# A change to a kernel

A Trainium2 kernel in raw Bass. Each change is traced through the code before it is run; then its result is given, and at the end why.

## The inputs

From the reference program:

~~~python
kernel_name = 'mk_flamingo_gated_d1_seqx_r4_ca9f71'
~~~

The reference program's inputs, by name, type and shape:

~~~text
x: float32 [4, 512, 256]
ctx_512: float32 [4, 1601, 128]
g_xattn: float32 [1]
g_ffn: float32 [1]
L0_xattn_Wk: float32 [256, 256]
L0_xattn_bk: float32 [256]
L0_xattn_Wq: float32 [256, 256]
L0_xattn_bq: float32 [256]
L0_xattn_Wv: float32 [256, 256]
L0_xattn_bv: float32 [256]
L0_xattn_Wck: float32 [128, 256]
L0_xattn_bck: float32 [256]
L0_xattn_Wcq: float32 [256, 256]
L0_xattn_bcq: float32 [256]
L0_xattn_Wcv: float32 [128, 256]
L0_xattn_bcv: float32 [256]
L0_xattn_Wp: float32 [256, 256]
L0_xattn_bp: float32 [256]
L0_ffn_sg: float32 [704, 256]
L0_ffn_su: float32 [704, 256]
L0_ffn_sd: float32 [256, 704]
L0_ffn_rg: float32 [7, 704, 256]
L0_ffn_ru: float32 [7, 704, 256]
L0_ffn_rd: float32 [7, 256, 704]
L0_ffn_wr: float32 [7, 256]
L0_ffn_rb: float32 [7]
~~~

## The kernel

This version passes the check below. Parts that the changes do not touch are left out, as marked.

~~~python
from contextlib import ExitStack
import numpy as np
import concourse.bass as bass
from concourse import mybir
F32 = mybir.dt.float32
BF16 = mybir.dt.bfloat16
U32 = mybir.dt.uint32
ACT = mybir.ActivationFunctionType
ALU = mybir.AluOpType
AX_X = mybir.AxisListType.X
P = 128
B, T, C = 4, 512, 256
TC, CC = 1601, 128
H, D = 16, 16
NB = 4
NU = B * H
TT = T // P
NT = B * TT
CT = -(-TC // P)
CTAIL = TC - (CT - 1) * P
VT = TT + CT
NE, I = 7, 704
# ... lines 23 to 29 left out
assert len(SHARED_CUTS) == IT == WHOLE + 1 and 2 * REST == P
WE = 4 * I + IT * C
NTOK = B * T
# ... lines 33 to 37 left out
SCALE = float(D) ** -0.5
EPS = 1e-5
LOW = -1e30
KROWS = 6 * D
MROWS = 2
VW = 32
CHUNK = 512
NCH = TC // CHUNK
TAIL = TC - NCH * CHUNK
MAX_PIECES = [("cross", qt, j) for qt in range(TT) for j in range(NCH)] + [("tail",), ("pair",), ("self", 2), ("self", 3)]
NMAX = len(MAX_PIECES)
X, Y = True, False
GROUPS = [[(X, 0, 0), (X, 1, 512)], [(X, 2, 0), (Y, 0, 512)], [(Y, 1, 0), (Y, 3, 384), (Y, 2, 512)],
          [(X, 3, 0), (X, 4, 512)], [(X, 5, 0), (X, 6, 512)], [(X, 7, 0), (X, 8, 512)],
          [(X, 9, 0), (X, 10, 512)], [(X, 11, 0), (X, 12, 512)]]
BUFFER = [0, 1, 2, 3, 4, 1, 5, 3]
BUF_AT = [0, 1024, 2048, 2816, 3840, 4864]
BUF_END = 5888
NG = len(GROUPS)
BATCHES = [[(X, 0), (X, 1), (X, 2), (Y, 0)], [(X, 3), (X, 4), (X, 5), (Y, 1)],
           [(X, 6), (X, 7), (X, 8), (Y, 2)], [(X, 9), (X, 10), (X, 11), (X, 12)]]
AFTER = [1, 4, 5, 7]
NPV = 2 * len(BATCHES)
def half_batch(i):
    batch, half = divmod(i, 2)
    out = []
    for cross, kt in BATCHES[batch]:
        first = 0 if cross else kt * P
        out.append((cross, kt, max(first, half * T // 2), (half + 1) * T // 2, first))
    if i == 2:
        out.append((Y, TT - 1, (TT - 1) * P, T, (TT - 1) * P))
    return [t for t in out if t[2] < t[3]]
MASKED = [(0, 1), (1, 2), (3, 2), (2, 2)]
# ... lines 71 to 78 stand in the diff
def schedule():
    out = []
    for g in range(NG):
        tiles = [("score", g, i) for i in range(len(GROUPS[g]))]
        out += tiles + [("max", 2 * g), ("values", g - 3)]
        if g == 4:
            out.append(("norm",))
        if g == 6:
            out.append(("rows",))
        out.append(("max", 2 * g + 1))
    return out
XN_BANK = [0, 1, 4, 5, 6, 4, 5, 6]
SCALE_LAG = 5
REST_AT = 6
OUTPUTS_AT = 10
# ... lines 94 to 100 stand in the diff
            step(i * heads + (h + 2), (h + 2) % NR, True, True, True)
    for u in range(heads * turns + 2, NU):
        step(u, u % NR, True, u + 1 < NU, u + 2 < NU)
FIRST_AHEAD = 16
AHEAD = 10
TURN_AHEAD = 4
PREP_CHUNKS = [(0, 401), (401, 801), (801, 1201), (1201, 1601)]
def width(cross, kt):
    return T if cross else T - kt * P
PE_ORDER = schedule()
def program(nc, a):
    ctx = ExitStack()
    with ctx:
        def sb(name, shape, dt=F32):
            return ctx.enter_context(nc.sbuf_tensor(name, shape, dt))
        def sem(name):
            return ctx.enter_context(nc.semaphore(name))
        q_parts = nc.dram_tensor("q_parts", (NU, D, 3, 2 * T), BF16, kind="Internal").ap()
        k_parts = nc.dram_tensor("k_parts", (NU, D, 3, T + TC), BF16, kind="Internal").ap()
        xn_rows = nc.dram_tensor("xn_rows", (NTOK, C), F32, kind="Internal").ap()
        ps = ctx.enter_context(nc.psum_tensor("ps", [P, 7, 512], F32))
        ps7 = ctx.enter_context(nc.psum_tensor("ps7", [P, 512], F32))
        x = sb("x", [P, NT, C])
# ... lines 124 to 131 stand in the diff
            end += n
        arena = sb("arena", [P, max(end, (NE + 1) * WE)])
        def region(part):
            return arena[:, place[part][0]:place[part][1]]
        v_all = region("values").rearrange("p (u t d) -> p u t d", u=NU, t=VT)
        big = region("big")
        ctxT = big
        identb = sb("identb", [P, P], BF16)
        maskq = sb("maskq", [P, 2 * P], BF16)
        ident = sb("ident", [P, P])
        masks = region("qst")[:, 0:2 * P]
        wq = region("wq").rearrange("p (w k c) -> p w k c", w=3, k=2)
        wck = region("wck")
        wv = region("wv").rearrange("p (k c) -> p k c", k=2)
        wcv = region("wcv")
        wp = sb("wp", [P, 2, C])
        bqk = sb("bqk", [P, 4, 2])
        bv = sb("bv", [P, 3, C])
        gates = sb("gates", [P, 2])
        tg = sb("tg", [P, 2])
        wr = sb("wr", [P, 2, NE])
        rb = sb("rb", [P, E8])
        desc = sb("desc", [P, E8])
        st = sb("st", [P, NT, 6])
        mv = sb("mv", [P, NT, 2])
        sd = sb("sd", [P, NT])
        rs = sb("rs", [P, NT])
# ... lines 159 to 167 stand in the diff
        mparts = sb("mparts", [P, 2, TT, MROWS], BF16)
        osb = work[:, 2 * T:3 * T]
        sums = sb("sums", [P, 2, TT, D + 1])
        rsum = sb("rsum", [P, 2, TT])
        yb = sb("yb", [P, 2, TT, D])
        router = sb("router", [P, 4 * NT * E8])
        lg, key, s1, s2 = [router[:, NT * E8 * i:NT * E8 * (i + 1)].rearrange("p (t e) -> p t e", t=NT)
                        for i in range(4)]
        wr_cols = yb.rearrange("p a b d -> p (a b d)")[:, 0:2 * VW].rearrange("p (k w) -> p k w", k=2)
        logit_rows = wp[:, :, :].rearrange("p k c -> p (k c)")
        took = key
        m1 = sb("m1", [P, NT])
        m2 = sb("m2", [P, NT])
# ... lines 181 to 188 left out
        def rt(*shape):
# ... lines 190 to 192 left out
            assert rt_end[0] <= NE * WE
            v = arena[:, o:o + n]
# ... lines 195 to 200 left out
        before, ones, slot_of, bounds, below, tile_no, tile_begin, token_no, spare_row = [
            rconst[:, c0:c1] for c0, c1 in ROUTE_AT]
# ... lines 203 to 221 left out
        empty = rt(NSLOT)
        result_at = rt(NSLOT)
        back = rt(NSLOT)
        weights = arena[:, 0:(NE + 1) * WE].rearrange("p (e w) -> p e w", e=NE + 1)
        wgus = weights[:, SHARED, 0:4 * I].rearrange("p (k i) -> p k i", k=2)
        wds = weights[:, SHARED, 4 * I:WE].rearrange("p (i c) -> p i c", i=IT)
        sg = shared[:, 0:2 * T].rearrange("p (b t) -> p b t", b=2)
        hT = [work[:, :].rearrange("p (i t) -> p i t", i=IT),
              shared[:, 2 * T:2 * T + IT * T].rearrange("p (i t) -> p i t", i=IT)]
        xg = wp
        yt = bv
        xgT = work[:, 0:4 * P].rearrange("p (b k t) -> p b k t", b=2, k=2)
        gate_s = work[:, 4 * P:4 * P + I].rearrange("p (c i) -> p c i", c=2)
# ... lines 235 to 241 stand in the diff
                 "shared_load routed_load route_load up_mm silu_done h_done down_mm acc_done gathered0 gathered1 turned xT_ready "
                 "up2_mm silu2_done h2_done h_turned hT_ready down2_mm y_ready scattered based routed").split()
        S = {n: sem(n) for n in names}
        scr = [S[f"scr{i}"] for i in range(NB)]
        stack = [S[f"stack{i}"] for i in range(NR)]
        sequence = [S["x_first"], S["seq1"], S["seq2"], S["seq3"]]
        gathered = [S["gathered0"], S["gathered1"]]
        block = ctx.enter_context(nc.Block())
        def sequences(b0, b1):
            return (x[:, b0 * TT:b1 * TT, :], a["x"][b0 * T:b1 * T].rearrange("(t p) c -> p t c", p=P))
        first_cols = PREP_CHUNKS[0][1]
        first_loads = [
            (wck, a["Wck"]), (wcv, a["Wcv"]), (ctxT[:, 0:first_cols], a["ctxT"][:, 0:first_cols]), (bqk[:, :, :], a["bqk"]),
        ]
        early_loads = [
            (bv[:, :, :], a["bvp"]), (ctxT[:, first_cols:TC], a["ctxT"][:, first_cols:TC]),
        ]
        weight_loads = [
            (ident[:, :], a["ident"]),
            (wq[:, 0], a["Wq"].rearrange("(k p) c -> p k c", p=P)),
            (wq[:, 1], a["Wcq"].rearrange("(k p) c -> p k c", p=P)),
            (wq[:, 2], a["Wk"].rearrange("(k p) c -> p k c", p=P)),
            (wv, a["Wv"].rearrange("(k p) c -> p k c", p=P)),
# ... lines 265 to 271 left out
        for b in range(1, B):
            later_loads.append((*sequences(b, b + 1), sequence[b]))
            for c0, c1 in ((b * TC, b * TC + TC // 2), (b * TC + TC // 2, (b + 1) * TC)):
                later_loads.append((ctxT[:, c0:c1], a["ctxT"][:, c0:c1], sequence[b]))
# ... lines 276 to 283 left out
        contexts = [mixed([("split", b, 3, hf, c0, c1) for hf in range(2) for c0, c1 in PREP_CHUNKS],
                          [("value", b, t) for t in range(TT, VT)]) for b in range(B)]
        own = [mixed([("split", b, t, hf, 0, T) for t in range(3) for hf in range(2)],
# ... lines 287 to 289 left out
        for b in range(B):
# ... lines 291 to 294 left out
            sections.append(section)
# ... lines 296 to 311 left out
        for n in split_of:
            if len(BIAS_AT) < NT and n > max(SETUP + 12, turn_at[len(BIAS_AT) // TT]):
                BIAS_AT.append(n)
        assert len(BIAS_AT) == NT
        def scratch(b, t, hf, c0, c1):
            dst, at = ((q_parts, 0), (q_parts, T), (k_parts, 0), (k_parts, T))[t]
            u0 = b * H + hf * (H // 2)
            return dst[u0:u0 + H // 2, :, :, at + c0:at + c1].rearrange("u d i c -> (u d) i c")
        def place_of(t):
            return (0, 1, 2) if t < 2 else (2, 1, 0)
        @block.sync
        def _(sp):
            for dst, src in first_loads:
                sp.dma_start(dst, src).then_inc(S["first_load"], 16)
            for dst, src in early_loads:
                sp.dma_start(dst, src).then_inc(S["early"], 16)
            dst, src = sequences(0, 1)
            sp.dma_start(dst, src).then_inc(S["x_first"], 16)
            for dst, src in weight_loads:
                sp.dma_start(dst, src).then_inc(S["loaded"], 16)
            RUNS = ((0, 48), (48, 80), (80, 96))
            def stack_load(u, r, run, q):
# ... lines 334 to 350 stand in the diff
                _, b, t, hf, c0, c1 = p
                s = split_of[n]
                i = s - (FIRST + NB)
# ... lines 354 to 360 stand in the diff
                sp.wait_ge(S["split_done"], s + 1)
                sp.dma_start(scratch(b, t, hf, c0, c1), cut[:, s % NB, :, 0:c1 - c0]).then_inc(scr[s % NB], 16)
# ... lines 363 to 377 stand in the diff
                sp.dma_start(weights[:, b, :], a["experts"][b]).then_inc(S["routed_load"], 16)
                sp.wait_ge(S["ln_done"], NT + TT * (b + 1))
                sp.dma_start(xn_rows[b * T:(b + 1) * T].rearrange("(t p) c -> p t c", p=P),
                             xn[:, b * TT:(b + 1) * TT, :]).then_inc(S["rows_out" if b else "first_rows"], 16)
            sp.dma_start(a["out"][NTOK:NTOK + P], xn[:, NT - 1, :]).then_inc(S["rows_out"], 16)
            for e in range(B, NE - 1):
                sp.dma_start(weights[:, e, :], a["experts"][e]).then_inc(S["routed_load"], 16)
            sp.wait_ge(S["routed"], 1)
            sp.dma_start(weights[:, NE - 1, :], a["experts"][NE - 1]).then_inc(S["routed_load"], 16)
            for b in range(B):
                sp.wait_ge(S["acc_done"], b + 1)
                sp.dma_start(a["out"][b * T:(b + 1) * T].rearrange("(t p) c -> p t c", p=P),
                             x[:, b * TT:(b + 1) * TT, :]).then_inc(S["based"], 16)
            sp.wait_ge(S["based"], 16 * B)
            sp.wait_ge(S["scattered"], 16 * NSLOT)
        @block.tensor
        def _(pe):
            def layer_turn(bank, b, k):
                for t in range(TT):
                    mm = pe.transpose(bank[:, t * P:(t + 1) * P], xn[:, b * TT + t, k * P:(k + 1) * P], ident[:, :])
# ... lines 398 to 422 stand in the diff
                n = v * NMAX + (c - 1 - MAXED)
                if not (isinstance(n, int) and n <= 0):
                    pe.wait_ge(S["max_red"], n)
                max_product(v, r, c, ps[:, 4 + c % 2, :]).then_inc(S["max_mm"], 1)
            def max_rows(v):
                pe.wait_ge(S["m_split"], v + 1)
                for i in range(2):
                    for t in range(TT):
                        r = 64 + 32 * i
                        mm = pe.matmul(ps7[r:r + MROWS, t * P:(t + 1) * P], mparts[:, i, t, :], identb[:, :],
                                       start=True, stop=True)
                mm.then_inc(S["rows_tr"], 1)
            pe.wait_ge(S["first_load"], FIRST_LOADS)
            for n, p in enumerate(pieces):
                bk = ps[:, n % 7, :]
                if n >= 7:
                    pe.wait_ge(S["prep_freed"], n - 6)
                b = p[1]
                if n == REST_OF_FIRST:
                    pe.wait_ge(S["early"], EARLY)
                if n == ROWS_AT:
                    max_rows(0)
                if b > 0 and n == begin[b]:
                    pe.wait_ge(sequence[b], 48)
# ... lines 447 to 453 stand in the diff
                    mm = max_product(v, v, c, bk)
                elif p[0] == "turn":
                    if p[2] == 0:
                        pe.wait_ge(S["loaded"], LOADED)
                        pe.wait_ge(S["ln_done"], TT * (b + 1))
                    mm = layer_turn(bk, b, p[2])
                elif p[0] == "split":
                    _, _, t, hf, c0, c1 = p
                    if t < 3:
                        pe.wait_ge(S["prep_freed"], turn_end[b])
                        for k in range(2):
                            mm = pe.matmul(bk, wq[:, t, k, hf * P:(hf + 1) * P], xnT[:, k, b * T:(b + 1) * T],
                                           start=(k == 0), stop=(k == 1))
                    else:
                        mm = pe.matmul(bk[:, 0:c1 - c0], wck[:, hf * P:(hf + 1) * P],
                                       ctxT[:, b * TC + c0:b * TC + c1], start=True, stop=True)
                else:
                    t = p[2]
                    if t < TT:
                        for k in range(2):
                            mm = pe.matmul(bk[:, 0:C], xnT[:, k, b * T + t * P:b * T + (t + 1) * P], wv[:, k, :],
                                           start=(k == 0), stop=(k == 1))
                    else:
                        k0 = (t - TT) * P
                        kn = min(P, TC - k0)
                        mm = pe.matmul(bk[0:kn, 0:C], ctxT[:, b * TC + k0:b * TC + k0 + kn], wcv[:, :],
                                       start=True, stop=True)
                mm.then_inc(S["prep_mm"], 1)
            def score(u, r, g, i):
                cross, kt, c0 = GROUPS[g][i]
                bk = ps[:, 2 * (g % 2) + c0 // 512, :]
# ... lines 485 to 495 stand in the diff
                pe.wait_ge(S["exp_done"], u * NG + (AFTER[i // 2] + 1))
                if i in NEEDS_MASKED:
                    pe.wait_ge(S["masked"], u * TT + NEEDS_MASKED[i])
                for cross, kt, a0, a1, first in half_batch(i):
                    rest = cross and kt == CT - 1
                    kn = CTAIL if rest else P
# ... lines 502 to 508 stand in the diff
                for item in PE_ORDER:
                    if item[0] == "score":
                        g = item[1]
                        if item[2] == 0:
                            if g == 0:
                                pe.wait_ge(S["rows_ready"], u * 2 + 2)
                            if prev or g >= 2:
                                pe.wait_ge(S["exp_done"], u * NG + (g - 1))
                        score(u, r, g, item[2])
                    elif item[0] == "values":
                        if item[1] < 0 and prev:
                            values(u - 1, (r - 1) % NR, NPV + item[1])
                        elif item[1] >= 0:
                            if item[1] == 0:
                                pe.wait_ge(S["v_ready"], u + 1)
                                if prev:
                                    pe.wait_ge(S["o_evac"], u)
                            values(u, r, item[1])
                    elif item[0] == "norm" and prev:
                        norm(u)
                    elif item[0] == "rows" and nxt:
                        if prev:
                            pe.wait_ge(S["sums_in"], u)
                        max_rows(u + 1)
                    elif item[0] == "max":
                        c = item[1]
                        if c < HALF and nxt:
                            max_piece(u + 1, (r + 1) % NR, c + HALF)
# ... lines 537 to 544 stand in the diff
                    mm = pe.transpose(ps7[:, t * P:(t + 1) * P], osb[:, t * P:(t + 1) * P], ident[:, :])
                mm.then_inc(S["norm_mm"], 1)
            pe.wait_ge(S["prep_freed"], len(pieces))
            run_steps(pe, step)
            pe.wait_ge(S["sums_in"], NU - 1)
            for i in range(3):
                values(NU - 1, (NU - 1) % NR, NPV - 3 + i)
            norm(NU)
            def logits():
                pe.wait_ge(S["wr_ready"], 1)
                pe.wait_ge(S["xn_freed"], 2 * B)
                for k in range(2):
                    for b in range(B):
                        mm = pe.matmul(ps7[VW * b:VW * (b + 1), :], wr_cols[:, k, :], xnT[:, k, b * T:(b + 1) * T],
                                       start=(k == 0), stop=(k == 1), skip_group_check=True)
                mm.then_inc(S["logits_mm"], 1)
            def turn_logits():
                pe.wait_ge(S["logits_out"], 1)
                for t in range(TT):
                    mm = pe.transpose(ps7[:, t * P:(t + 1) * P], logit_rows[:, t * P:(t + 1) * P], ident[:, :])
                mm.then_inc(S["logits_turned"], 1)
            pe.wait_ge(S["late"], LATE)
            pe.wait_ge(S["y_done"], NU)
# ... lines 568 to 572 left out
            def project(b):
                pe.wait_ge(S["y_freed"], 2 * b + 2)
                for t in range(b * TT, (b + 1) * TT):
                    bk = ps[:, 4 + t % 3, 0:C]
                    if t >= 3:
                        pe.wait_ge(S["x2_ready"], t - 2)
                    for k in range(2):
                        mm = pe.matmul(bk, xnT[:, k, t * P:(t + 1) * P], wp[:, k, :], start=(k == 0), stop=(k == 1))
# ... lines 581 to 591 left out
            def shared_up(tb, it0=0, it1=IT):
                for it in range(it0, it1):
# ... lines 594 to 598 left out
                    for j, w0 in enumerate((it * P, I + REST + it * P) if it < WHOLE else (it * P,)):
                        for k in range(2):
                            mm = pe.matmul(ps[:, 2 * (k0 % 2) + j, :], wgus[:, k, w0:w0 + P],
                                           xnT[:, k, tb * T:(tb + 1) * T], start=(k == 0), stop=(k == 1))
                    mm.then_inc(S["up_mm"], 1)
            def shared_down(tb, t0=0, t1=TT):
# ... lines 605 to 607 left out
                for t in range(t0, t1):
                    out = ps[:, 4 + t // 2, (t % 2) * C:(t % 2 + 1) * C]
# ... lines 610 to 620 left out
            def fill_table(c):
                for n in range(4 * c, 4 * c + 4):
                    pe.wait_ge(S["lane_ready"], n + 1)
                    for j in range(4):
                        mm = pe.matmul(ps7[:, 0:2 * NSLOT], in_lane[:, n % 2, j, :], row_in[:, 4 * (n % 4) + j, :],
# ... lines 626 to 641 left out
            def down(i, e, half):
                if half == 0:
                    pe.wait_ge(S["hT_ready"], i * 2 + 2)
                    if not (isinstance(i, int) and i == 0):
                        pe.wait_ge(S["y_ready"], i)
                for it in range(half * IT // 2, (half + 1) * IT // 2):
                    m = CUTS[it][1]
                    o = 4 * I + it * C
                    mm = pe.matmul(ps[:, 4, 0:C], hidT[0:m, it, :], weights[0:m, bass.ds(e, 1), o:o + C],
# ... lines 651 to 653 left out
            def turn_hidden(i):
                for c in range(2):
                    pe.wait_ge(S["h2_done"], i * 2 + (c + 1))
                    bank = ps[:, 6, :] if c == 0 else ps7
# ... lines 658 to 715 left out
        def _(act):
# ... lines 717 to 719 left out
            def first_part(n):
                _, b, t, hf, c0, c1 = pieces[n]
                s = split_of[n]
                act.wait_ge(S["prep_mm"], n + 1)
                if s >= NB:
                    act.wait_ge(scr[s % NB], 16 * (s // NB))
                act.activation(cut[:, s % NB, place_of(t)[0], 0:c1 - c0], ps[:, n % 7, 0:c1 - c0], ACT.Identity,
                               bias=bqk[:, t, hf:hf + 1]).then_inc(S["hi_done"], 1)
            def second_part(n):
                _, b, t, hf, c0, c1 = pieces[n]
                s = split_of[n]
                act.wait_ge(S["prep_freed"], n + 1)
                act.activation(cut[:, s % NB, place_of(t)[1], 0:c1 - c0], res[:, s % NB, 0:c1 - c0], ACT.Copy
                               ).then_inc(S["mid_done"], 1)
            def rows(v, r):
# ... lines 735 to 741 stand in the diff
            first_part(splits[0])
            for n, n_next in zip(splits, splits[1:]):
                first_part(n_next)
                second_part(n)
                if n < ROWS_AT <= n_next:
                    rows(0, 0)
                for b in range(B):
                    if n < turn_at[b] - LN_STD_AT[b] <= n_next:
                        deviations(1 + b, b, b + 1)
                if n < SETUP + 7 <= n_next:
                    act.wait_ge(S["masks_load"], MASKS)
                    act.activation(tg[:, :], gates[:, :], ACT.Tanh).then_inc(S["tanh_done"], 1)
            second_part(splits[-1])
            def sums_out(u):
                act.wait_ge(S["pv_done"], u * NPV)
                act.activation(osb[:, :], ps[:, 6, :], ACT.Copy).then_inc(S["o_evac"], 1)
            def step(u, r, prev, nxt, nxt2):
                for g in range(NG):
                    act.wait_ge(S["qk_done"], u * NG + (g + 1))
                    if prev or FREED[g] > 0:
                        act.wait_ge(S["pv_done"], u * NPV + FREED[g])
                    n = sum(width(c, kt) for c, kt, _ in GROUPS[g])
                    c0 = BUF_AT[BUFFER[g]]
                    act.activation(pr[:, c0:c0 + n],
                                   ps[:, 2 * (g % 2):2 * (g % 2) + 2, :].rearrange("p b n -> p (b n)")[:, 0:n],
                                   ACT.Exp, scale=SCALE).then_inc(S["exp_done"], 1)
                    if g == 2 and prev:
                        if isinstance(u, int) and u == 1:
                            for i in range(NB):
                                act.wait_ge(scr[i], 16 * len(range(i, NSPLIT, NB)))
                        sums_out(u)
                    if g == 6 and nxt:
                        rows(u + 1, (r + 1) % NR)
            run_steps(act, step)
            sums_out(NU)
            for n in range(8):
                b, k = divmod(n, 2)
                act.wait_ge(S["y_turned"], n + 1)
                act.activation(xnT[:, k, b * T:(b + 1) * T], ps[:, n % 4, :], ACT.Copy).then_inc(S["y_freed"], 1)
            def xn_out(b):
                for n in (2 * b, 2 * b + 1):
                    act.wait_ge(S["xn_turned"], n + 1)
                    act.activation(xnT[:, n % 2, b * T:(b + 1) * T], ps[:, XN_BANK[n], :], ACT.Copy).then_inc(S["xn_freed"], 1)
# ... lines 785 to 803 left out
            act.activation(logit_rows, ps7[:, :], ACT.Copy).then_inc(S["logits_out"], 1)
# ... lines 805 to 808 left out
            act.activation(running[:, 0, LEAD:, :].rearrange("p t e -> p (t e)"), ps[:, 6, NT * E8:2 * NT * E8], ACT.Copy
# ... lines 810 to 813 left out
            act.activation(table, ps7[:, 0:NSLOT], ACT.Copy)
            act.activation(slot_weight[:, :], ps7[:, NSLOT:2 * NSLOT], ACT.Copy).then_inc(S["table_out"], 1)
            def turn(i):
# ... lines 817 to 819 left out
                for c in range(2):
                    act.wait_ge(S["h_turned"], i * 2 + (c + 1))
                    bank = ps[:, 6, :] if c == 0 else ps7
                    m = CUTS[2][1]
                    act.activation(hidT[:, 3 * c:3 * c + 2, :].rearrange("p i t -> p (i t)"), bank[:, 0:2 * P], ACT.Copy)
                    act.activation(hidT[0:m, 3 * c + 2, :], bank[0:m, 2 * P:3 * P], ACT.Copy).then_inc(S["hT_ready"], 1)
            turn(0)
            with act.Fori(1, NSLOT) as i:
                turn(i)
        @block.gpsimd
        def _(pool):
            pool.memset(v_all[:, :, VT - 1, :], 0.0).then_inc(S["pool_chain"], 1)
            pool.wait_ge(S["pool_chain"], 1)
            pool.memset(vst[:, :, :, D + 1:VW], 0.0).then_inc(S["pool_chain"], 1)
# ... lines 834 to 845 stand in the diff
                _, b, t, hf, c0, c1 = p
                s = split_of[n]
                w = c1 - c0
                if s:
                    pool.wait_ge(S["split_done"], s)
                pool.wait_ge(S["mid_done"], s + 1)
                pool.tensor_tensor(cut[:, s % NB, place_of(t)[2], 0:w], res[:, s % NB, 0:w],
                                   cut[:, s % NB, place_of(t)[1], 0:w], ALU.subtract).then_inc(S["split_done"], 1)
                if n in BIAS_AT:
                    tile = BIAS_AT.index(n)
                    pool.wait_ge(S["bias_gated"], 1)
                    pool.wait_ge(S["ln_done"], (tile // TT + 1) * TT)
                    pool.wait_ge(S["split_done"], s + 1)
                    pool.tensor_tensor(x[:, tile, :], x[:, tile, :], bv[:, 2, :], ALU.add).then_inc(S["x_biased"], 1)
# ... lines 860 to 866 stand in the diff
                pool.wait_ge(S["rsum_ready"], u)
                pool.tensor_tensor(yb[:, :, :, :], sums[:, :, :, 0:D],
                                   rsum[:, :, :].unsqueeze(3).to_broadcast([P, 2, TT, D]), ALU.mult).then_inc(S["y_parts"], 1)
                pool.wait_ge(S["y_parts"], u)
                pool.tensor_tensor(dst, yb[:, 0, :, :], yb[:, 1, :, :], ALU.add).then_inc(S["y_done"], 1)
            def mask(u, n0, n1):
                for n in range(n0, n1):
                    kt, g = MASKED[n]
                    exps = pr[:, WHERE[Y, kt]:WHERE[Y, kt] + P]
                    pool.wait_ge(S["exp_done"], u * NG + (g + 1))
                    pool.nop(nofuse=True)
                    pool.affine_select(out=exps, in_=exps, pattern=[[1, P]], compare_op=ALU.is_ge, fill=0.0, base=0,
                                       channel_multiplier=-1).then_inc(S["masked"], 1)
                    pool.wait_ge(S["masked"], u * TT + (n + 1))
            def step(u, r, prev, nxt, nxt2):
                mask(u, 0, 1)
                if nxt:
                    if prev:
                        pool.wait_ge(S["pv_done"], u * NPV)
                    value_copy(u + 1, (r + 1) % NR)
                    pool.wait_ge(S["v_ready"], u + 2)
                mask(u, 1, TT)
# ... lines 889 to 894 stand in the diff
            run_steps(pool, step)
            head_output(NU)
            def gather(i):
                if i >= 2:
                    pool.wait_ge(S["turned"], i - 1)
                pool.indirect_dma_start(out=xg[:, i % 2, :], out_offset=None, in_=xn_rows,
                                        in_offset=bass.IndirectOffsetOnAxis(slot_table[:, i, 0:1], 0)
                                        ).then_inc(gathered[i % 2], 16)
            def scatter(i):
                if i:
                    pool.wait_ge(S["scattered"], i * 16)
                else:
                    pool.wait_ge(S["based"], 16 * B)
                pool.wait_ge(S["y_ready"], i + 1)
                pool.indirect_dma_start(out=a["out"], out_offset=bass.IndirectOffsetOnAxis(slot_table[:, i, 1:2], 0),
                                        in_=yt[:, i % 2, :], in_offset=None, compute_op=ALU.add).then_inc(S["scattered"], 16)
# ... lines 911 to 920 left out
        def _(dve):
# ... lines 922 to 938 left out
            def reduce_bank(v, c, out):
                piece = MAX_PIECES[c]
                if c == 0 and not (isinstance(v, int) and v == 0):
                    dve.wait_ge(S["m_all"], v)
                if piece[0] == "pair" and not (isinstance(v, int) and v == 0):
                    dve.wait_ge(S["m_split"], v)
                if piece[0] == "cross":
                    m = mx[:, piece[1], piece[2]:piece[2] + 1]
                elif piece[0] == "tail":
                    m, out = mx[:, :, NCH], out[:, 0:TT * TAIL].rearrange("p (q k) -> p q k", q=TT)
# ... lines 949 to 953 left out
            def reduce_piece(v, c):
                dve.wait_ge(S["max_mm"], v * NMAX + (c + 1 - MAXED))
                reduce_bank(v, c, ps[:, 4 + c % 2, :]).then_inc(S["max_red"], 1)
            def max_parts(v, i):
                if i == 0:
                    if not (isinstance(v, int) and v == 0):
                        dve.wait_ge(S["max_red"], v * NMAX + (NMAX - MAXED))
# ... lines 961 to 970 left out
            dve.wait_ge(S["pool_chain"], 1)
            for n, p in enumerate(pieces):
                bk = ps[:, n % 7, :]
# ... lines 974 to 996 left out
                if p[0] == "max":
                    _, v, c = p
                    reduce_bank(v, c, bk).then_inc(S["prep_freed"], 1)
# ... lines 1000 to 1003 left out
                elif p[0] == "turn":
                    dve.tensor_copy(xnT[:, p[2], b * T:(b + 1) * T], bk).then_inc(S["prep_freed"], 1)
                elif p[0] == "split":
                    _, _, t, hf, c0, c1 = p
                    s = split_of[n]
                    dve.wait_ge(S["hi_done"], s + 1)
                    if s >= NB:
                        dve.wait_ge(S["split_done"], s - NB + 1)
                    dve.scalar_tensor_tensor(out=res[:, s % NB, 0:c1 - c0], in0=bk[:, 0:c1 - c0],
                                             scalar=bqk[:, t, hf:hf + 1], in1=cut[:, s % NB, place_of(t)[0], 0:c1 - c0],
                                             op0=ALU.add, op1=ALU.subtract).then_inc(S["prep_freed"], 1)
                else:
                    t = p[2]
                    kn = CTAIL if t == VT - 1 else P
                    dve.tensor_tensor(v_all[0:kn, b * H:(b + 1) * H, t, :],
                                      bk[0:kn, 0:C].rearrange("p (h d) -> p h d", h=H),
                                      bv[0:kn, 0 if t < TT else 1, :].rearrange("p (h d) -> p h d", h=H),
                                      ALU.add).then_inc(S["prep_freed"], 1)
            def add_rest(u):
                dve.wait_ge(S["o_evac"], u)
                dve.tensor_tensor(osb[0:VW, :], osb[0:VW, :], ps7[P - VW:P, :], ALU.add).then_inc(S["rest_added"], 1)
            def outputs(u, i):
                nm = ps7[:, :].rearrange("p (t q w) -> p t q w", t=TT, q=4)
                if i == 0:
                    dve.wait_ge(S["norm_mm"], u)
                    if not (isinstance(u, int) and u == 1):
                        dve.wait_ge(S["y_parts"], u - 1)
                    dve.tensor_copy(sums[:, 0, :, :], nm[:, :, 3, 0:D + 1])
                    dve.tensor_reduce(sums[:, 1, :, :], nm[:, :, 0:3, 0:D + 1].rearrange("p t q d -> p t d q"),
                                      AX_X, ALU.add).then_inc(S["sums_in"], 1)
                if i == 1:
                    dve.wait_ge(S["sums_in"], u)
                    dve.reciprocal(rsum[:, :, :], sums[:, :, :, D]).then_inc(S["rsum_ready"], 1)
# ... lines 1037 to 1049 left out
            add_rest(NU)
            for i in range(2):
                outputs(NU, i)
# ... lines 1053 to 1064 left out
            dve.wait_ge(S["y_done"], NU)
# ... lines 1066 to 1080 left out
            for t in range(NT):
                dve.wait_ge(S["proj_mm"], t + 1)
                dve.scalar_tensor_tensor(out=x[:, t, :], in0=ps[:, 4 + t % 3, 0:C], scalar=tg[:, 0:1], in1=x[:, t, :],
# ... lines 1084 to 1096 left out
            for b in range(B):
                ins = dve.tensor_tensor(lg[:, b * TT:(b + 1) * TT, 0:NE],
                                        ps7.rearrange("p (t b w) -> p t b w", t=TT, b=B)[:, :, b, 0:NE],
                                        rb[:, 0:NE].unsqueeze(1).to_broadcast([P, TT, NE]), ALU.add)
            link(ins)
            def first_largest(src, m, s):
                full = [P, NT, E8]
                link(dve.tensor_reduce(m[:, :], src[:, :, :], AX_X, ALU.max))
                link(dve.tensor_tensor(s[:, :, :], src[:, :, :], m[:, :].unsqueeze(2).to_broadcast(full), ALU.is_equal))
# ... lines 1106 to 1121 left out
            def shared_out(tb):
                dve.wait_ge(S["down_mm"], tb + 1)
                for t in range(TT):
                    n = tb * TT + t
                    ins = dve.scalar_tensor_tensor(out=x[:, n, :], in0=ps[:, 4 + t // 2, (t % 2) * C:(t % 2 + 1) * C],
# ... lines 1127 to 1196 left out
            def result(i, b, first):
# ... lines 1198 to 1200 left out
                dve.tensor_scalar(yt[:, b, :], ps[:, 4, 0:C], slot_weight[:, bass.ds(i, 1)], None, ALU.mult
# ... lines 1202 to 1233 left out
def kernel(**inputs):
# ... lines 1235 to 1248 left out
    def expert_weights(g, u, d, cuts):
        dn = np.zeros((P, IT, C), np.float32)
        for it, (i0, m) in enumerate(cuts):
            dn[:m, it] = d.T[i0:i0 + m]
        gate, up = [w.T.reshape(2, P, I).transpose(1, 0, 2) for w in (g, u)]
# ... lines 1254 to 1257 left out
        return np.concatenate(ups + [dn.reshape(P, IT * C)], axis=1)
    experts = [expert_weights(i["rg"][e], i["ru"][e], i["rd"][e], CUTS) for e in range(NE)]
    experts.append(expert_weights(i["sg"], i["su"], i["sd"], SHARED_CUTS))
    arrays = {
        "x": i["x"].reshape(B * T, C),
        "ctxT": i["ctx_512"].transpose(2, 0, 1).reshape(CC, B * TC),
        "Wq": i["Wq"], "Wcq": i["Wcq"], "Wk": i["Wk"], "Wck": i["Wck"], "Wv": i["Wv"], "Wcv": i["Wcv"], "Wp": i["Wp"],
        "bqk": np.stack([i[n].reshape(2, P).T for n in ("bq", "bcq", "bk", "bck")], axis=1),
        "bvp": np.stack([over(i[n], C) for n in ("bv", "bcv", "bp")], axis=1),
        "gates": np.concatenate([over(i["g_xattn"], 1), over(i["g_ffn"], 1)], axis=1),
        "wrT": i["wr"].T,
        "rb": np.concatenate([over(i["rb"], NE), np.zeros((P, 1), np.float32)], axis=1),
        "experts": np.stack(experts), "route": route,
# ... lines 1271 to 1276 left out
    aps["out"] = nc.dram_tensor("out", (NTOK + P, C), F32, kind="ExternalOutput").ap()
    program(nc, aps)
    r = run_bass_kernel_spmd(nc, [{"in_" + k: v for k, v in arrays.items()}], core_ids=[0])
    return r.results[0]["out"][0:NTOK].reshape(B, T, C)
~~~

## The check

Each version is built for the chip and then run in the instruction-level simulator with its race detector on. The run must end, and the outputs must be finite and agree with the reference within bounds. A version can fail by a data race, a semaphore race, a deadlock, NaN or inf, wrong values, a read of memory that it has not written, or a refusal by the build. The simulator fills memory that was never written with NaN and refuses most reads of bytes that still belong to an earlier tile. The race detector takes semaphore waits and drains, with what follows from them, as order. Queue order serves between TensorE's matmuls and transposes, except in the row-tile case below; on another engine it does not order a compute instruction's write after an earlier compute instruction's read, whatever the distance. It also counts as data races, when nothing orders them, two engines on one PSUM bank and 32-partition quadrant, reads included; two matmuls from different row tiles of one tiling mode into one bank and quadrant; and two Pool instructions in which different Q7 cores both read or both write the same 16 partitions, the cores being counted from each operand's start partition. A wait on an engine's compute instruction covers its earlier compute instructions. Most reads of SBUF or PSUM bytes last written under another tensor's name are refused, padding included.

## Change 1, to the kernel above

~~~diff
--- before.py
+++ after.py
@@ -71,8 +71,10 @@
 NEEDS_MASKED = {0: 1, 2: 3, 5: 4}
 FREED = [-6, -2, -2, 0, -2, 2, 0, 4]
 WHERE = {(c, kt): BUF_AT[BUFFER[g]] + c0 for g, grp in enumerate(GROUPS) for c, kt, c0 in grp}
-NR = 3
+NR = 4
+VR = 2
 CPAD = CT * P
+KSIZE, QSIZE = (T + CPAD) // 2, T
 HALF = NMAX // 2
 MAXED = NMAX + HALF
 LN_SUMS_AT, LN_STD_AT, LN_ROWS_AT = [15, 20, 20, 20], [10, 15, 15, 15], [8, 11, 11, 11]
@@ -94,7 +96,7 @@
 def run_steps(eng, step):
     step(0, 0, False, True, True)
     step(1, 1, True, True, True)
-    heads = 2 * NR
+    heads = NR
     turns = (NU - 2 - 2) // heads
     with eng.Fori(0, turns) as i:
         for h in range(heads):
@@ -124,8 +126,8 @@
         xnT = sb("xnT", [P, 2, B * T])
         shared = sb("shared", [P, NT * C])
         xn = shared[:, :].rearrange("p (t c) -> p t c", t=NT)
-        parts = [("values", NU * VT * D), ("big", B * TC), ("kst", NR * (T + CPAD) // 2), ("qst", NR * T),
-                 ("vst", NR * VT * VW), ("wq", 6 * C), ("wck", C), ("wv", 2 * C), ("wcv", C), ("res", NB * 512)]
+        parts = [("values", NU * VT * D), ("big", B * TC), ("kst", (NR - 1) * KSIZE), ("qst", (NR - 1) * QSIZE),
+                 ("vst", VR * VT * VW), ("wq", 6 * C), ("wck", C), ("wv", 2 * C), ("wcv", C), ("res", NB * 512)]
         place, end = {}, 0
         for part, n in parts:
             place[part] = (end, end + n)
@@ -159,9 +161,15 @@
         work = sb("work", [P, 3 * 1024])
         cut = work[:, :].bitcast(BF16).rearrange("p (b i t) -> p b i t", b=NB, i=3)
         res = region("res").rearrange("p (b t) -> p b t", b=NB)
-        qst = region("qst").bitcast(BF16).rearrange("p (r i t) -> p r i t", r=NR, i=2)
-        kst = region("kst").bitcast(BF16).rearrange("p (r t) -> p r t", r=NR)
-        vst = region("vst").rearrange("p (r t w) -> p r t w", r=NR, t=VT)
+        last_at = place["wq"][0]
+        assert last_at + KSIZE + QSIZE <= place["wv"][0]
+        kst = [region("kst")[:, r * KSIZE:(r + 1) * KSIZE] for r in range(NR - 1)]
+        qst = [region("qst")[:, r * QSIZE:(r + 1) * QSIZE] for r in range(NR - 1)]
+        kst.append(arena[:, last_at:last_at + KSIZE])
+        qst.append(arena[:, last_at + KSIZE:last_at + KSIZE + QSIZE])
+        kst = [k.bitcast(BF16) for k in kst]
+        qst = [q.bitcast(BF16).rearrange("p (i t) -> p i t", i=2) for q in qst]
+        vst = region("vst").rearrange("p (r t w) -> p r t w", r=VR, t=VT)
         pr = big[:, 0:BUF_END]
         mx = sb("mx", [P, TT, NCH + 1])
         mneg = sb("mneg", [P, 2, TT])
@@ -235,7 +243,7 @@
         hid = work[:, 4 * P + I:4 * P + 2 * I].rearrange("p (c i) -> p c i", c=2)
         hidT = work[:, 4 * P + 2 * I:4 * P + 2 * I + IT * P].rearrange("p (i t) -> p i t", i=IT)
         names = ("loaded first_load early late masks_load x_first seq1 seq2 seq3 setup_done ln_done std_ready sqrt_done prep_mm prep_freed hi_done mid_done "
-                 "split_done scr0 scr1 scr2 scr3 stack0 stack1 stack2 v_ready qk_done exp_done pv_done max_mm max_red "
+                 "split_done scr0 scr1 scr2 scr3 stack0 stack1 stack2 stack3 v_ready qk_done exp_done pv_done max_mm max_red "
                  "m_all m_hi m_split rows_tr rows_ready masked o_evac rest_added norm_mm sums_in rsum_ready y_parts y_done  dve_chain "
                  "pool_chain y_turned y_freed proj_mm xn_turned xn_freed x2_ready tanh_done bias_gated x_biased wr_ready logits_mm logits_out logits_turned gap_ready exp2_done "
                  "first_rows rows_out took_ready counts_mm counts_out lane_ready table_mm table_out "
@@ -334,17 +342,17 @@
                 d0, d1 = RUNS[run]
                 n = (d1 - d0) // D
                 if q:
-                    dst = qst[d0:d1, r, :, :].rearrange("p i t -> p (i t)")
+                    dst = qst[r][d0:d1, :, :].rearrange("p i t -> p (i t)")
                     src = q_parts[bass.ds(u, 1), :, 0:n, :]
                 else:
-                    dst = kst[d0:d1, r, 0:T + TC]
+                    dst = kst[r][d0:d1, 0:T + TC]
                     src = k_parts[bass.ds(u, 1), :, 3 - n:3, :]
                 sp.dma_start(dst, src.rearrange("a d i t -> (a i) d t")).then_inc(stack[r], 16)
             def stack_loads(u, r):
                 for run in range(3):
                     stack_load(u, r, run, True)
                     stack_load(u, r, run, False)
-            first_stacks = [(r, r, run, q) for r in range(NR) for run in range(3) for q in (True, False)]
+            first_stacks = [(r, r, run, q) for r in range(NR - 1) for run in range(3) for q in (True, False)]
             for n, p in enumerate(pieces):
                 if p[0] != "split":
                     continue
@@ -354,7 +362,7 @@
                 if i == 0:
                     for k in range(NB):
                         sp.wait_ge(scr[k], 16 * len(range(k, FIRST, NB)))
-                    sp.wait_ge(S["pool_chain"], 6)
+                    sp.wait_ge(S["pool_chain"], 3 * NR)
                     sp.wait_ge(S["setup_done"], 1)
                 if 0 <= i < len(first_stacks):
                     stack_load(*first_stacks[i])
@@ -363,15 +371,15 @@
                 if s in LOAD_AFTER:
                     dst, src, landed = later_loads[LOAD_AFTER.index(s)]
                     sp.dma_start(dst, src).then_inc(landed, 16)
+            stack_loads(NR - 1, NR - 1)
             for i in range(NB):
                 sp.wait_ge(scr[i], 16 * len(range(i, NSPLIT, NB)))
             with sp.Fori(0, NU // NR - 1) as i:
                 for r in range(NR):
                     sp.wait_ge(S["qk_done"], i * (NR * NG) + NG * (r + 1))
                     stack_loads(i * NR + (NR + r), r)
+            sp.wait_ge(S["qk_done"], NU * NG)
             sp.dma_start(weights[:, SHARED, :], a["experts"][SHARED]).then_inc(S["shared_load"], 16)
-            sp.wait_ge(S["qk_done"], (NU - NR) * NG)
-            stack_loads(NU - 1, (NU - 1) % NR)
             sp.wait_ge(S["pv_done"], NU * NPV)
             sp.dma_start(rconst, a["route"]).then_inc(S["route_load"], 16)
             for b in range(B):
@@ -398,25 +406,26 @@
                 return mm
             def max_product(v, r, c, out):
                 kind = MAX_PIECES[c][0]
-                qx = qst[0:KROWS, r, 1, :]
-                qs = qst[0:KROWS, r, 0, :]
+                qx = qst[r][0:KROWS, 1, :]
+                qs = qst[r][0:KROWS, 0, :]
+                ks = kst[r]
                 if kind == "cross":
                     _, qt, j = MAX_PIECES[c]
                     mm = pe.matmul(out, qx[:, qt * P:(qt + 1) * P],
-                                   kst[0:KROWS, r, T + j * CHUNK:T + (j + 1) * CHUNK], start=True, stop=True)
+                                   ks[0:KROWS, T + j * CHUNK:T + (j + 1) * CHUNK], start=True, stop=True)
                 elif kind == "tail":
                     for qt in range(TT):
                         mm = pe.matmul(out[:, qt * TAIL:(qt + 1) * TAIL], qx[:, qt * P:(qt + 1) * P],
-                                       kst[0:KROWS, r, T + NCH * CHUNK:T + TC], start=True, stop=True)
+                                       ks[0:KROWS, T + NCH * CHUNK:T + TC], start=True, stop=True)
                 elif kind == "pair":
                     pe.matmul(out[:, 0:2 * P], identb[:, :], maskq[:, :], start=True, stop=False)
-                    pe.matmul(out[:, 0:P], qs[:, 0:P], kst[0:KROWS, r, 0:P], start=False, stop=True)
-                    pe.matmul(out[:, 2 * P:4 * P], qs[:, P:2 * P], kst[0:KROWS, r, 0:2 * P], start=True, stop=False)
+                    pe.matmul(out[:, 0:P], qs[:, 0:P], ks[0:KROWS, 0:P], start=False, stop=True)
+                    pe.matmul(out[:, 2 * P:4 * P], qs[:, P:2 * P], ks[0:KROWS, 0:2 * P], start=True, stop=False)
                     mm = pe.matmul(out[:, 3 * P:4 * P], identb[:, :], maskq[:, 0:P], start=False, stop=True)
                 else:
                     qt = MAX_PIECES[c][1]
                     n = (qt + 1) * P
-                    pe.matmul(out[:, 0:n], qs[:, qt * P:(qt + 1) * P], kst[0:KROWS, r, 0:n], start=True, stop=False)
+                    pe.matmul(out[:, 0:n], qs[:, qt * P:(qt + 1) * P], ks[0:KROWS, 0:n], start=True, stop=False)
                     mm = pe.matmul(out[:, n - P:n], identb[:, :], maskq[:, 0:P], start=False, stop=True)
                 return mm
             def max_piece(v, r, c):
@@ -447,7 +456,7 @@
                 if p[0] == "max":
                     _, v, c = p
                     if v == 0 and c == 0:
-                        pe.wait_ge(S["pool_chain"], 6)
+                        pe.wait_ge(S["pool_chain"], 3 * NR)
                         pe.wait_ge(S["setup_done"], 1)
                     if c == 0:
                         pe.wait_ge(stack[v], 96)
@@ -485,11 +494,11 @@
                 o0 = c0 % 512
                 w = width(cross, kt)
                 if cross:
-                    mm = pe.matmul(bk[:, 0:w], kst[0:KROWS + MROWS, r, T + kt * P:T + (kt + 1) * P],
-                                   qst[0:KROWS + MROWS, r, 1, :], start=True, stop=True)
+                    mm = pe.matmul(bk[:, 0:w], kst[r][0:KROWS + MROWS, T + kt * P:T + (kt + 1) * P],
+                                   qst[r][0:KROWS + MROWS, 1, :], start=True, stop=True)
                 else:
-                    mm = pe.matmul(bk[:, o0:o0 + w], kst[0:KROWS + MROWS, r, kt * P:(kt + 1) * P],
-                                   qst[0:KROWS + MROWS, r, 0, kt * P:T], start=True, stop=True)
+                    mm = pe.matmul(bk[:, o0:o0 + w], kst[r][0:KROWS + MROWS, kt * P:(kt + 1) * P],
+                                   qst[r][0:KROWS + MROWS, 0, kt * P:T], start=True, stop=True)
                 if i == len(GROUPS[g]) - 1:
                     mm.then_inc(S["qk_done"], 1)
             def values(u, r, i):
@@ -502,7 +511,7 @@
                     q = 3 if rest or not cross else kt % 3
                     sums_of = (ps7 if rest else ps[:, 6, :])[32 * q:32 * q + VW, a0:a1]
                     c0 = WHERE[cross, kt] + a0 - first
-                    mm = pe.matmul(sums_of, vst[0:kn, r, TT + kt if cross else kt, :], pr[0:kn, c0:c0 + a1 - a0],
+                    mm = pe.matmul(sums_of, vst[0:kn, r % VR, TT + kt if cross else kt, :], pr[0:kn, c0:c0 + a1 - a0],
                                    start=(i == 0 or rest), stop=(i >= NPV - 2), skip_group_check=True)
                 mm.then_inc(S["pv_done"], 1)
             def step(u, r, prev, nxt, nxt2):
@@ -537,8 +546,10 @@
                         elif c >= HALF and nxt2:
                             if c == HALF:
                                 r2 = (r + 2) % NR
-                                pe.wait_ge(stack[r2], (u + 2 - r2) * 32 + 96)
+                                pe.wait_ge(stack[r2], (u + 2 - r2) * (96 // NR) + 96)
                             max_piece(u + 2, (r + 2) % NR, c - HALF)
+                if isinstance(u, int) and u == 1:
+                    pe.wait_ge(S["pool_chain"], 3 * NR + 3)
             def norm(u):
                 pe.wait_ge(S["rest_added"], u)
                 for t in range(TT):
@@ -735,7 +746,7 @@
                 act.wait_ge(S["rows_tr"], v + 1)
                 for i in range(2):
                     p0 = 64 + 32 * i
-                    act.activation(qst[KROWS:KROWS + MROWS, r, i, :], ps7[p0:p0 + MROWS, :], ACT.Copy
+                    act.activation(qst[r][KROWS:KROWS + MROWS, i, :], ps7[p0:p0 + MROWS, :], ACT.Copy
                                    ).then_inc(S["rows_ready"], 1)
             act.wait_ge(S["first_load"], FIRST_LOADS)
             splits = sorted(split_of)
@@ -834,12 +845,15 @@
             pool.wait_ge(S["pool_chain"], 2)
             pool.memset(vst[:, :, :, D:D + 1], 1.0).then_inc(S["pool_chain"], 1)
             pool.wait_ge(S["pool_chain"], 3)
-            pool.memset(kst[0:KROWS, :, T + TC:T + CPAD], 0.0).then_inc(S["pool_chain"], 1)
-            pool.wait_ge(S["pool_chain"], 4)
-            pool.memset(kst[KROWS:KROWS + MROWS, :, 0:T + TC], 1.0).then_inc(S["pool_chain"], 1)
-            pool.wait_ge(S["pool_chain"], 5)
-            pool.memset(kst[KROWS:KROWS + MROWS, :, T + TC:T + CPAD], 0.0).then_inc(S["pool_chain"], 1)
-            pool.wait_ge(S["pool_chain"], 6)
+            def fill_rows(r, n):
+                pool.memset(kst[r][0:KROWS, T + TC:T + CPAD], 0.0).then_inc(S["pool_chain"], 1)
+                pool.wait_ge(S["pool_chain"], n + 1)
+                pool.memset(kst[r][KROWS:KROWS + MROWS, 0:T + TC], 1.0).then_inc(S["pool_chain"], 1)
+                pool.wait_ge(S["pool_chain"], n + 2)
+                pool.memset(kst[r][KROWS:KROWS + MROWS, T + TC:T + CPAD], 0.0).then_inc(S["pool_chain"], 1)
+                pool.wait_ge(S["pool_chain"], n + 3)
+            for r in range(NR - 1):
+                fill_rows(r, 3 + 3 * r)
             for n, p in enumerate(pieces):
                 if p[0] != "split":
                     continue
@@ -860,7 +874,7 @@
                     pool.wait_ge(S["x_biased"], tile + 1)
             def value_copy(v, r):
                 src = v_all[:, bass.ds(v, 1), :, :]
-                pool.tensor_copy(vst[:, r:r + 1, :, 0:D], src).then_inc(S["v_ready"], 1)
+                pool.tensor_copy(vst[:, r % VR:r % VR + 1, :, 0:D], src).then_inc(S["v_ready"], 1)
             def head_output(u):
                 v = u - 1
                 dst = xn[:, bass.ds(v // H * TT, TT), bass.ds(v % H * D, D)]
@@ -889,6 +903,8 @@
                 if prev:
                     head_output(u)
                     pool.wait_ge(S["y_done"], u)
+                if isinstance(u, int) and u == 0:
+                    fill_rows(NR - 1, 3 * NR)
             pool.wait_ge(S["prep_freed"], len(pieces))
             value_copy(0, 0)
             pool.wait_ge(S["v_ready"], 1)
~~~

### Trace

1. The hunks in order.
 - Constants: NR 3→4, VR=2, KSIZE, QSIZE=T.
 - run_steps: heads 2*NR=6 → NR=4.
 - parts: kst and qst hold three slots, vst holds VR=2.
 - Views: kst and qst become lists. Slot 3 lies in the arena at place["wq"][0], over wq and wck.
 - names: stack3 is added.
 - sync: stack_load indexing, first_stacks over 3 slots, pool_chain wait 12, stack_loads(3,3) after the pieces loop, Fori(0, NU//NR-1), a qk_done wait before the shared load, tail load removed.
 - PE: max_product, score and values indexing; pool_chain waits; stack threshold formula; a new wait in step 1.
 - ACT: rows indexing.
 - Pool: fill_rows per slot, value_copy modulo VR, slot 3 fill in step 0.

2. Sizes. CT = ceil(1601/128) = 13, CPAD = 1664, KSIZE = (512+1664)/2 = 1088 words, QSIZE = 512. Slot 3 needs 1600 words. wq is 6*256 = 1536 and wck 256, so wv starts 1792 past wq; 1600 ≤ 1792 and the assert holds. VT = 17, NU*VT*D = 64*17*16 = 17408; big = 6404; kst 3264; qst 1536; vst 2*17*32 = 1088 (was 1632); wq 1536, wck 256, wv 512, wcv 128, res 2048. end = 34180, against 34724 before. The other bound (NE+1)*WE = 8*(2816+6*256=4352) = 34816 exceeds both, so the arena does not grow. The masks view uses qst[:,0:256], inside slot 0 as before.

3. Bitcast forms. kst[r] is [P,1088] fp32, giving [P,2176] bf16, which is T+CPAD. qst[r] gives [P,1024], split i=2, t=512. The q load destination is d0:d1 × 1024 and its source n groups × 1024. The shapes match.

4. Loop trips. NU = 64; turns = (64-2-2)//4 = 15, so 60 units. `run_steps` shows step(i*heads+(h+2), (h+2)%NR, ...) for units 2..61, then range(62, 64). With heads = 4, unit i*4+h+2 modulo 4 is (h+2)%4, so r is right. v parity: r%2 = u%2, since 4 is even. For the tail, u%NR gives 2 and 3. The value_copy argument is (r+1)%4, modulo 2 = (u+1)%2. For previous values, (r-1)%4%2 = (u-1)%2. Parities hold.

5. Stack thresholds. Slot r2 of unit v=u+2 has received (v-r2)/4+1 loads of 96. The formula gives (v-r2)*24+96, and 96//4 = 24: v=6, r2=2 → 192. Correct. For v=3, u=1, r2=3 → 0+96, which the sync stack_loads(3,3) satisfies. The prep pieces wait stack[v] ≥ 96 for v = 0, 1; MAXED = NMAX+HALF covers unit 0 and half of unit 1. Unit 2's first half is done in step 0 (c≥HALF, nxt2), and unit 3's first half in step 1.

6. Reload order. sync Fori(0, 15): i=0, r=0 waits qk_done ≥ 8, then loads unit 4 into slot 0. Is slot 0 still read by then? Unit 0 scores are complete at 8, and its max pieces were earlier. ACT's rows(0,0) write precedes the scores. i=14, r=3: waits 14*32+32 = 480, loads unit 14*4+7 = 63. All 64 units are loaded. Step 61 is the last with nxt2 (u+2=63), at r2=3; the threshold is 60*24+96 = 1536 = 16*96. Correct.
 The load of unit u+4 into slot r is issued after step u, and the first read is in step u+2. No deadlock: unit 4 is needed in step 2 and loaded after step 0.

7. Semaphore race on stack[r]: 96 more increments start once qk_done passes unit u's scores. The wait for unit u's own load (in step u-2) precedes those scores on PE, so it is ordered before them. Sync loading slot 0 for unit 8 needs qk_done 40, after unit 4's scores, hence after PE's wait for unit 4's stack. Closed.

8. Slot 3 overlays wq and wck. Who reads them last? PE split and turn matmuls, in the pieces loop. Sync stack_loads(3,3) is issued after the sync pieces loop, whose last action waits split_done ≥ s+1 for the last split. That split's subtract follows mid_done, which follows prep_freed, which follows the prep_mm of that split; PE's wq and wck reads end at the last split. The wait covers every wq/wck matmul, because queue order on PE and the completion chain cover earlier ones. wck is likewise read by splits only. Closed for the load.
 The initial DMA writes of wq and wck are waited by PE (first_load, loaded) before their reads, so they too are covered.

9. DRAM read after write: stack_loads(3,3) reads q_parts[3] and k_parts[3], written by scratch DMAs. These are unit 3 in batch 0, hf=0. The slot-3 load now comes BEFORE the loop that waits scr[i] ≥ 16*len(range(i, NSPLIT, NB)). Does anything earlier cover it? At i==0 sync waits scr[k] ≥ 16*len(range(k, FIRST, NB)), the first FIRST splits. Those evidently contain batch 0, because first_stacks loads units 0..2, and units 0..7 share u0:u0+H//2 with hf=0. So unit 3's rows come from the same DMAs as unit 0's. Closed, provided i reaches 0 in the loop, as the first stacks require.

10. Fill of slot 3. Pool's fill_rows(3, 12) runs in step 0, after head_output (absent there). It writes rows 0:96, columns T+TC:T+CPAD, and rows 96:98. Semaphore: 3 initial + 3*3 = 12 afterwards = 3*NR. The n arguments are 3, 6, 9, and then 12; the final value 15 = 3*NR+3. PE waits 15 at the end of step 1. Pool before step 0 waits prep_freed ≥ len(pieces), so all PE prep reads are over. The memset columns T+TC..T+CPAD are disjoint from the DMA's 0:T+TC in rows 0:96, and rows 96:98 are not touched by the DMA. At word level, bf16 column 2113 is odd, so the adjacent bytes differ without overlap. The old code split the same way.

11. PE reads of slot 3 before its fill: in step 1, max_product for unit 3 reads 0:KROWS and columns up to T+TC only, written by the load. Score of unit 3 in step 3 reads rows 96:98 and the padding, after the wait 15 at the end of step 1. Other users of pool_chain: the printed DVE wait is for 1, and the waits at 12 are met exactly. Are there later pool_chain increments or waits in left-out lines such as 911–920? They are unseen. Anything numeric there would be on the routing part; the printed hunk updates none of them.

12. That last point asks whether a later pool_chain threshold matters. Old total was 6, new total 15. A hidden wait for 7 would now be met early; nothing printed shows one.

13. ACT rows(3,3) in step 2 writes qst[3][96:98], over wq bytes. It is ordered after rows_tr, following PE prep. ACT's earlier accesses do not touch wq. PE score waits rows_ready u*2+2. Reuse: rows(u+1) in step u rewrites slot (u+1)%4, last read by unit u-3's scores; ACT has waited qk_done beyond that.

14. vst with two slots. Unit u+1's copy goes into slot (u+1)%2, last read by values of unit u-1. Step u in Pool waits pv_done ≥ u*NPV before value_copy(u+1) when prev; that is all values through unit u-1. Closed. For u=0, value_copy(1) goes to slot 1, unused. Could this deadlock? Values of u-1 finish in step u on PE at items g<3 (indices g-3 <0: NPV-3..NPV-1), waiting themselves for exp_done and masked of unit u-1, behind the waits of the scores and max pieces in front of them. For step 0, v_ready ≥1. Pool's mask(u,0,1) precedes and needs exp_done group 2 (value 1+1) only. Fine.
 The copy also needs v_all whole, guaranteed by prep_freed.

15. Shared weights load. It goes to weights[:, SHARED], index 7: words 30464..34816. The slot-3 arena range starts at 17408+6404+3264+1536+1088 = 29700 and runs to 31300. That overlaps SHARED, and sync now waits qk_done ≥ 512 first, after unit 63's scores and all max pieces. vst is 28612..29700, below 30464. The old order put vst, at 28612+..., elsewhere too; now it is clear. Pool's fill and ACT's rows writes precede those scores through pool_chain and rows_ready. Expert loads wait pv_done ≥ 512 next. Closed.

16. Race detector on the reload against slot 3's fill: memset columns differ from DMA columns in rows 0:96. Name checks: everything is the arena tensor. The Pool memset on partitions 96:98 starts at a quadrant and is legal, as are the ACT writes at 96. fill_rows(3) against sync's first stack load is disjoint. Against the initial wq DMA write and PE reads: prep_freed ≥ len(pieces) implies PE's waits on loaded; closed.

17. MASK of first_stacks: 18 entries, as before; NR-1 = 3. The reads of masks (qst slot 0) are still guarded by setup_done. Semaphores: one more name; the count is near a hundred by the printed list, below the 256 on the core, of which some are reserved.

18. Forecast: the riskiest new access is the slot-3 load over wq and wck, closed by `sp.wait_ge(S["split_done"], s + 1)` of the last split; next is the slot-3 fill, closed by `pe.wait_ge(S["pool_chain"], 3 * NR + 3)`. No fault is found; the remainder lies in unprinted lines.

Verdict before the run: it passes the check (chance of passing: 82 in 100).

### Result

The version failed with a data race.

~~~text
RaceCondition: Single-core race (core 0)
WRITE(arena) without proper synchronization with prior op WRITE(arena) that updates stack3 to 32, but this WRITE only waited on stack3 >= 0. The prior op is SDMA packets on HWDGE queue of SP (qSPDynamicHW) engines 0,1,2 (#102 on engine 0).
The two writes touch different bytes of one aligned 4-byte SBUF block, which the hardware read-modify-writes as a unit.
Prior Instruction I-216 :  SP DMACopy out=[dt.bfloat16@arena_set+59400:[[69632, 48], [1, 1], [1, 2113]]] in=[dt.bfloat16@k_parts_set+304272:[[2113, 3], [6339, 16], [1, 2113]]] queue=qSPDynamicHW mode=Copy oob_is_err=True cce_op=AluOpType.bypass single_packet=False ant_dge_precooked=False  update:S[stack3]+=16
Current Instruction I-4076 :  PL Memset wait:S[masked]>=4 out=[dt.bfloat16@arena_set+61513:[[69632, 96], [1, 63]]] mode=Const constant=0  update:S[pool_chain]++1
~~~

## Trying a fix

The message names two unordered writes. I-216 is a K load of slot 3: 2113 bf16 columns from arena offset 59400, so its last column is 61512. I-4076 is Pool's first memset in `fill_rows(NR - 1, 3 * NR)`, from 61513. Columns 61512 and 61513 are two halves of one 4-byte word, which a write replaces as a unit, so disjoint bytes do not suffice. Slots 0 to 2 are filled before sync's `pool_chain` wait for 12 lets their loads start. The added `stack_loads(NR - 1, NR - 1)` has no such wait for slot 3, whose fill counts 13 to 15. The repair must order fill and load. Making sync wait for 15 restores fill before load and also keeps PE's reads, which follow `stack[3]`, away from the memset; a Pool wait on `stack3` would leave those beside it.

~~~diff
--- before.py
+++ after.py
@@ -372,4 +372,5 @@
                     dst, src, landed = later_loads[LOAD_AFTER.index(s)]
                     sp.dma_start(dst, src).then_inc(landed, 16)
+            sp.wait_ge(S["pool_chain"], 3 * NR + 3)
             stack_loads(NR - 1, NR - 1)
             for i in range(NB):
~~~

Count 15 comes after all three slot 3 memsets, so every slot 3 load follows them; later reloads follow through `qk_done`. The new risk is a deadlock: Pool reaches the fill in step 0 after three groups of exponentials, which need only slots 0 to 2, loaded earlier. PE first needs `stack3` in step 1, and sync's next loop would wait for step 0's scores anyway. The left-out uses of `pool_chain`, or a second hidden race, remain the risk. Chance of passing: 85 in 100.

The patched version passed the check.

The run confirms that ordering slot 3's load after its fill removes the race and that no deadlock or second fault follows; the patched version was not run on a chip. The patch cures the fault. By the printed lines, count 13, the memset on rows 0:96, should be enough, since the loads never touch rows 96:98; that version was not run. The patch gives up the overlap of this load with Pool's step 0 up to the fill.

## Why change 1 failed

The deciding rule, that a DMA write and an engine write to different bytes of one aligned 4-byte SBUF block still conflict, comes from the message. Before the change, SP's wait for 6 put every padding memset ahead of the first stack load. The block also holds the last real key, so a lost half could change a score. The Trainium skill's SBUF page reports that DMAs into SBUF write exactly the intended bytes at element-aligned addresses, but it does not speak of two unordered writes into one 4-byte word. No chip run of these two unordered writes is shown here, so harm on a chip is unclear.

The trace in hindsight. Step 10 went wrong: "bf16 column 2113 is odd, so the adjacent bytes differ without overlap." It had the odd column and assumed without checking that separate bytes suffice. It then closed on "The old code split the same way", though the old code also had a wait that covered every slot. Step 16 repeats the mistake with "memset columns differ from DMA columns" and "disjoint".

Steps 8 and 9 tested the new load against PE's reads of wq and wck and against the scratch writes, but never asked which wait ordered it with the late fill. The printed lines showed none: the load follows SP's pieces loop directly, while the fill sits in Pool's step 0. Step 18 named `pe.wait_ge(S["pool_chain"], 3 * NR + 3)` as the wait that closes the fill, yet it comes after both writes may have run. It orders PE's reads and not the two writers.

Two slips had no part in the failure. Step 2 took wcv as 128 words, but the parts list gives it C = 256, so end is 34308 against 34852 before. The bound 34816 therefore does not exceed both, and the arena shrinks from 34852 to 34816 words; that it does not grow still holds. Step 8 counted the turn matmuls among the readers of wq and wck, but `layer_turn` reads xn and ident.

To carry over. When a buffer slot gets its load and its padding fill at new places, check that a wait orders the two writers, and look for a DMA write and an engine write that meet inside one aligned 4-byte SBUF block, as at an odd bf16 column: this checker counts them as a race when nothing orders them, although their bytes differ.
